# A change to a kernel

A Trainium2 kernel in raw Bass. Each change is traced through the code before it is run; then its result is given, and at the end why.

## The inputs

The reference program's inputs, by name, type and shape:

~~~text
x: float32 [625, 768]
src: int32 [10000]
dst: int32 [10000]
edge_type_34: int32 [10000]
edge_type_8: int32 [10000]
L0_gnn_W1: float32 [8, 768, 768]
L0_gnn_root1: float32 [768, 768]
L0_gnn_b1: float32 [768]
L0_gnn_W2: float32 [8, 768, 768]
L0_gnn_root2: float32 [768, 768]
L0_gnn_b2: float32 [768]
L1_gnn_W_rel: float32 [34, 768, 768]
L1_gnn_W_root: float32 [768, 768]
L1_gnn_b_rgcn: float32 [768]
L1_gnn_W_gcn: float32 [768, 768]
L1_gnn_b_gcn: float32 [768]
L2_gnn_W1: float32 [768, 768]
L2_gnn_a_src1: float32 [8, 96]
L2_gnn_a_dst1: float32 [8, 96]
L2_gnn_b1: float32 [768]
L2_gnn_W2: float32 [768, 768]
L2_gnn_a_src2: float32 [1, 768]
L2_gnn_a_dst2: float32 [1, 768]
L2_gnn_b2: float32 [768]
L3_gnn_W: float32 [64, 64]
L3_gnn_attn_l: float32 [1, 12, 64]
L3_gnn_attn_r: float32 [1, 12, 64]
L3_gnn_W_res: float32 [64, 64]
~~~

## The kernel

This version passes the check below. Parts that the changes do not touch are left out, as marked.

~~~python
from contextlib import ExitStack
import concourse.bass as bass
from concourse import mybir
ALU = mybir.AluOpType
ACT = mybir.ActivationFunctionType
AX = mybir.AxisListType
F32 = mybir.dt.float32
F32R = mybir.dt.float32r
F16 = mybir.dt.float16
I32 = mybir.dt.int32
P = 128
N, D, E = 625, 768, 10000
NG = -(-N // P)
NP = NG * P
LAST = N - (NG - 1) * P
KT = D // P
HALF = D // 2
EP, EC = 125, 80
NT = 84
# ... lines 20 to 24 left out
TO = NG - TC
NVB = 8
# ... lines 27 to 32 stand in the diff
EPS = 1e-5
ds = bass.ds
def gnn_kernel(nc, a, out):
    ctx = ExitStack()
    with ctx:
        def sb(name, shape, dt=F32):
            return ctx.enter_context(nc.sbuf_tensor(name, shape, dt))
# ... lines 40 to 50 stand in the diff
                pass
        arena = sb("arena", [P, 6528 + GB * D])
        raw = arena[:, 0:4608].rearrange("p (b k n) -> p b k n", b=2, k=KT)
        ust = arena[:, 4608:6528].rearrange("p (g n) -> p g n", g=NG)
        gat = arena[:, 6528:6528 + GB * D].rearrange("p (b n) -> p b n", b=GB)
        ring = arena[:, 6528 - (RB - GB) * D:6528 + GB * D].rearrange("p (b n) -> p b n", b=RB)
# ... lines 57 to 61 left out
        rowD = arena[:, 8320:9600].rearrange("p (b n) -> p b n", b=2)
        mx_scr = [arena[:, o:o + NP] for o in (7040, 9600, 10240)]
# ... lines 64 to 70 stand in the diff
        CT = counts[:, 1]
        rad = counts[:].rearrange("p a g n -> p (a g n)").bitcast(F16)
        RC = 10
# ... lines 74 to 76 left out
        vec = sb("vec", [P, 2, D])
# ... lines 78 to 127 left out
        tab = sb("tab", [P, 4, NT])
# ... lines 129 to 135 left out
        wgt = sb("wgt", [P, 2, NT])
# ... lines 137 to 145 left out
        ov = sb("ov", [1, 2, NV + 1], I32)
        kinv = sb("kinv", [P, NG, 64])
        ident = sb("ident", [P, P])
        iota = sb("iota", [P, P + 2])
# ... lines 150 to 164 left out
        bd = arena[:, 8832:9088].rearrange("p (k n) -> p k n", k=2)
# ... lines 166 to 168 left out
        ps = ctx.enter_context(nc.psum_tensor("ps", [P, 8, 512], F32))
        psf = ps[:].rearrange("p b n -> p (b n)")
        U = nc.dram_tensor("U", [R1 * NP, D], F32, kind="Internal").ap()
        UMAIN = R1 * TO * P
        urow_d = nc.dram_tensor("urow_d", [R1 * NP, 1], F32, kind="Internal").ap()
        h_d = nc.dram_tensor("h_d", [NP, D], F32, kind="Internal").ap()
# ... lines 175 to 187 stand in the diff
        hc_in = [sem("hc_in0"), sem("hc_in1")]
        vw_in = [[sem(f"vw_in{k}{j}") for j in range(2)] for k in range(2)]
        v_st = [sem(f"v_st{j}") for j in range(2)]
        k_in = [sem("k_in0"), sem("k_in1")]
        g_in = [sem(f"g_in{b}") for b in range(RB)]
        A = [{m: sem(f"{m}_{n}") for m in ("al_ok row_tp row_cp row_st rs0 rd0 mx mx_ok cl_ok c_ok z_ok l_ok p_ok o_mm o_ev"
                                           + (" rs1 rd1 o_cp o_tp o_r" if n != 1 else "")).split()} for n in range(3)]
        FT_BANK = (0, 4, 6)
        HEADS = ((H2, C2), (1, D), (H3, C3))
        AL = [al_all[:, 0:NG * 4 * H].rearrange("p (g k h) -> p g k h", g=NG, k=4) for H, _ in HEADS]
        Q_C1, Q_C2 = 0, 2 * (R0 + 1)
        Q_L1 = 2 * Q_C2
# ... lines 200 to 202 left out
        Q_REL = Q_L1 + 2
# ... lines 204 to 206 left out
        ST_C1, ST_C2, ST_L1 = 0, 2 * R0, 4 * R0
        def terms(b):
# ... lines 209 to 214 stand in the diff
            if i is None:
                return [r for n in range(5) for r in lists_at(k, None, 5 * j + n)]
            return [R1 // 2 * k + r for r in sides_at(R1 // 2, i)]
# ... lines 218 to 220 left out
        def each_further(eng, n_ov, steps):
            with eng.Fori(0, NV // NVB) as b:
                with eng.If(b * NVB < n_ov):
                    with eng.Fori(0, NVB // 2) as i:
                        for k in range(2):
                            c = b * NVB + i * 2 + k
                            with eng.If(c < n_ov):
                                steps(c, k, b * (NVB // 2) + i)
        def sums(c0, g=None):
            if g is None:
                return ps[:, 0:NG, :] if c0 == 0 else psf[:, 512 * NG:512 * NG + 256 * NG].rearrange("p (g n) -> p g n", g=NG)
# ... lines 232 to 240 stand in the diff
                for i in range(2):
                    sp.dma_start(w64[:, k, 64 * i:64 * i + 64], a[name]).then_inc(S["w64_in"], 16)
            def load(it, o, src):
                sp.wait_ge(S["w_lo"], o + 2 * it + 1)
# ... lines 245 to 249 left out
            def store(it, o, r, hf):
                for g in range(NG):
                    sp.wait_ge(S["evac"], 5 * (o + 2 * it) + g + 3)
                    sp.dma_start(U[ds(r * NP + g * P, P), hf * HALF:(hf + 1) * HALF], ust[:, g, :]).then_inc(u_st[g], 16)
            def phase(Wr, root, o, nr, after):
                def pair(it):
                    for j in range(2):
                        load(it, o + 2 + j, rel(Wr, it + 1, j))
                        store(it, o + j, it, j)
                        f = 2 * it + j + (0 if o == Q_C1 else ZN // 2)
                        sp.dma_start(U[ds(f * ZR + R0 * NP, ZR), :].rearrange("r (c n) -> (r c) n", n=256).rearrange("(t p) n -> p t n", p=96),
                                     z16[0:96].bitcast(F32).unsqueeze(1).to_broadcast([96, ZR * D // 256 // 96, 256])
# ... lines 262 to 272 stand in the diff
                    sp.wait_ge(S["key_ok"], 1)
                    sp.dma_start(urow_d.rearrange("(r n) o -> r (n o)", n=NP), urow).then_inc(S["urow_st"], 16)
                    lo = NT // 18 + 1
                with sp.Fori(lo, nr - 1) as it:
                    pair(it)
# ... lines 278 to 282 left out
            def vector(name, v):
                if v >= 2:
                    sp.wait_ge(S["vec_ok"], v - 1)
# ... lines 286 to 290 left out
                sp.dma_start(vec[:, v % 2, :], src.partition_broadcast(P)).then_inc(v_in[v % 2], 16)
# ... lines 292 to 338 left out
            def attention(n, v, bias):
# ... lines 340 to 349 left out
                def pair(it):
                    for j in range(2):
                        sp.wait_ge(s["row_cp"], 2 * (2 * it + j) + 2)
                        spread(rows_d[n, ds(2 * it + j + 2, 1), :], j, rowS, s[f"rs{j}"])
                    for j in range(2):
                        sp.wait_ge(s["z_ok"], 5 * (2 * it + j) + 5)
                        spread(rows_d[n, ds(2 * it + j + 2 + H, 1), :], j, rowD, s[f"rd{j}"])
# ... lines 357 to 367 left out
            attention(1, 9, "L2_gnn_b2")
            vector("L3_gnn_attn_l", 10)
# ... lines 370 to 389 stand in the diff
                               pattern=[[1, EP]], channel_multiplier=-1).then_inc(S["consts"], 1)
            pool.memset(ones[:], 1.0).then_inc(S["consts"], 1)
            pool.memset(z16[:], 0.0).then_inc(S["consts"], 1)
            pool.memset(zer[:], 0.0).then_inc(S["consts"], 1)
            pool.iota(iota[:], [[1, P + 2]], base=0, channel_multiplier=0, allow_small_or_imprecise_dtypes=True).then_inc(S["consts"], 1)
            pool.iota(iota16[:], [[1, NP + 1]], base=0, channel_multiplier=0, allow_small_or_imprecise_dtypes=True).then_inc(S["consts"], 1)
            pool.iota(iota128[:], [[P, EC]], base=0, channel_multiplier=0, allow_small_or_imprecise_dtypes=True).then_inc(S["consts"], 1)
            def indices(table, it, j, k):
                pool.tensor_copy(ixb[:, j:j + GB], ix[:, table, ds(GU * it + j, GB)]).then_inc(S["pool_idx"], 1)
                pool.wait_ge(S["pool_idx"], NT // GB * k + 2 * it + j // GB + 1)
                pool.sem_inc(S["pool_nop"], 1)
            def gathers(phase):
                table = (0, 0, 3)[phase]
                for t in range(NT):
                    pool.wait_ge(S["agg_pe"], NT * phase + t + 1)
                    b = (NT * phase + t) % RB
                    pool.indirect_dma_start(out=ring[:, b, :], out_offset=None, in_=U[0:NP * (R0, R0, R1)[phase], :],
                                            in_offset=bass.IndirectOffsetOnAxis(ap=ix[:, table, t:t + 1], axis=0)).then_inc(g_in[b], 16)
            pool.wait_ge(S["srt_tab"], 1)
            pool.wait_ge(S["kinv_st"], 16)
            with pool.Fori(0, NT // GU) as it:
                for j in range(GU):
                    if j % GB == 0:
                        pool.wait_ge(S["w_done"], 2 * it + j // GB + 1)
                        indices(2, it, j, 0)
                    pool.indirect_dma_start(out=kgat[:, j, :], out_offset=None, in_=kinv_d,
                                            in_offset=bass.IndirectOffsetOnAxis(ap=ixb[:, j:j + 1], axis=0)).then_inc(k_in[j // GB], 16)
            pool.wait_ge(S["w_done"], NT // GB + 2)
# ... lines 418 to 424 stand in the diff
            pool.wait_ge(S["l_ix"], 1)
            pool.wait_ge(S["h_st"], 16)
            pool.wait_ge(S["hT_tp"], 3 * KT)
            pool.wait_ge(S["urow_st"], 16)
            def urow_out(b):
                pool.wait_ge(k_in[b % 2], 16 * GB * (NT // GU + b // 2 + 1))
                pool.tensor_copy(ix[:, 3, GB * b:GB * (b + 1)], urow_g[:, GB * (b % 2):GB * (b % 2 + 1)]).then_inc(S["urow_ok"], 1)
            for b in range(R1 // 2):
# ... lines 433 to 438 left out
                if b == 0:
                    pool.wait_ge(S["l_ix"], 2)
                    pool.indirect_dma_start(out=h[:, 2 * TC, :], out_offset=None, in_=h_d,
                                            in_offset=bass.IndirectOffsetOnAxis(ap=vidx[:], axis=0)).then_inc(S["v_in"], 16)
# ... lines 443 to 456 left out
                    pool.sem_inc(S["pool_nop"], 1)
# ... lines 458 to 465 left out
                pool.sem_inc(S["pool_nop"], 1)
            gathers(2)
        @block.scalar
        def _(act):
            cp, rl = ACT.Copy, ACT.Relu
            def split(it, o):
                act.wait_ge(w_in[o % 2], 16 * (it + o // 2 + 1))
                act.wait_ge(S["steps"], 5 * (o + 2 * it) + 5)
                act.activation(w_hi[:, o % 2], raw[:, o % 2], cp).then_inc(S["w_hi"], 1)
            def evac(it, o, g, dst, stored):
                s = 5 * (o + 2 * it) + g
                act.wait_ge(S["steps"], s + 11)
                if stored is not None:
                    act.wait_ge(u_st[g], stored)
                act.activation(dst, ps[:, (o + g) % 2, 0:HALF] if len(dst.shape) == 2 else
                               ps[:, (o + g) % 2, 0:HALF].rearrange("p (h c) -> p h c", h=dst.shape[1]), cp).then_inc(S["evac"], 1)
            def ln(i):
                act.wait_ge(S["ln_var"], i + 1)
                act.activation(std[:], var[:], ACT.Sqrt).then_inc(S["ln_std"], 1)
            def transpose(k, fn):
                for kt in range(KT):
                    act.wait_ge(S["hT_tp"], KT * k + kt + 1)
                    b = 2 * (kt % 2)
                    act.activation(hT_hi[:, kt, :], psf[:, 512 * b:512 * b + NP], fn).then_inc(S["hT_hi"], 1)
            def phase(o, nr, st):
                def pair(it, first=False):
                    for j in range(2):
                        split(it, o + j + 1)
                        for g in range(NG):
                            evac(it, o + j, g, ust[:, g, :], None if first and j == 0 else 16 * (st + 2 * it + j))
                lo = 0
                if st == 0:
                    pair(0, True)
# ... lines 499 to 508 stand in the diff
            def further_hi(k, q, j):
                act.wait_ge(vw_in[k][j], 16 * q + 16)
                act.activation(w_hi[:, j], raw_v[k][:, j], cp).then_inc(S["v_hi"], 1)
# ... lines 512 to 516 left out
            def relations(o, st):
# ... lines 518 to 523 left out
                def pair(it, last):
                    for rr in range(2):
                        for j in range(2):
                            end = last and rr == 1
                            if not (end and j == 1):
                                act.wait_ge(w_in[1 - j], 16 * (2 * it + rr + j + Q_REL // 2 + 1))
                                act.wait_ge(S["steps"], S_REL + 4 * TC * it + TC * (2 * rr + j) + 10)
                                act.activation(w_hi[:, 1 - j], raw[:, 1 - j], cp).then_inc(S["w_hi"], 1)
                            else:
                                further_part(0)
                                act.wait_ge(S["steps"], S_REL + 4 * TC * it + TC * (2 * rr + j) + 10)
                                further_hi(0, 0, 0)
                            for g in range(TC):
                                k = TC * (2 * rr + j) + g
                                act.wait_ge(S["steps"], S_REL + 4 * TC * it + k + 11)
                                act.wait_ge(u_st[TC * j + g], 16 * (2 * it + rr + st))
                                act.activation(ust[:, TC * j + g, :], ps[:, g, 0:HALF], cp).then_inc(S["evac"], 1)
                                if TC * j + g < 3 and not end:
                                    hc_part(it + rr, 1 - rr, TC * j + g)
# ... lines 543 to 550 left out
                act.sem_inc(S["evac"], S_SKIP)
            def further():
# ... lines 553 to 555 left out
                act.wait_ge(S["ov_ok"], 1)
                n_ov = act.value_load(ov[0:1, 0, NV:NV + 1], min_val=0, max_val=NV)
                def tile(c, m, q):
                    r = act.value_load(ov[0:1, 0, ds(c, 1)], min_val=0, max_val=R1 - 1)
                    k = act.value_load(ov[0:1, 1, ds(c, 1)], min_val=0, max_val=TO - 1)
                    for j in range(2):
                        act.wait_ge(S["v_mm"], 2 * c + j + 1)
                        act.wait_ge(v_st[j], 16 * c + 16)
                        act.activation(ust[:, j, :], ps[:, 4 + j, 0:HALF], cp).then_inc(S["v_ev"], 1)
# ... lines 565 to 567 left out
                    for j in range(2):
                        act.wait_ge(S["v_ev"], 2 * c + j + 3)
                        act.dma_start(U[ds(r * (TO * P) + k * P, P), j * HALF:(j + 1) * HALF], ust[:, j, :]).then_inc(v_st[j], 16)
                    with act.If(c + 1 < n_ov):
                        further_part(c + 1)
# ... lines 573 to 579 stand in the diff
            ln(0)
# ... lines 581 to 592 stand in the diff
                act.activation(CT[:, s, :], psf[:, 512 * b:512 * b + NP], cp).then_inc(S["ct_cp"], 1)
            act.wait_ge(S["deg_ok"], 1)
            act.activation(std[:], deg[:], ACT.Sqrt).then_inc(S["deg_sq"], 1)
            transpose(3, cp)
# ... lines 597 to 608 left out
            def logs(n):
                if n == 0:
                    act.wait_ge(S["ct_ln"], 1)
                for t in range(NG):
                    act.activation(cl_hi[:, t, :], CT[:, t, :], cp).then_inc(S["cl_hi"], 1)
            def rows(n):
# ... lines 615 to 623 left out
            def tiles_(n, out_tile):
                H, s = HEADS[n][0], A[n]
                def z(it, i):
# ... lines 627 to 630 left out
                    act.activation(zt[:, t, :], rowD[:, j % 2, :], rl,
                                   bias=AL[n][:, t, 3, ds(2 * it + j, 1)], scale=0.8).then_inc(s["z_ok"], 1)
                def e(it, i):
# ... lines 634 to 636 left out
                    act.activation(out_tile(i % 2, i % NG), zt[:, i % NG, :], ACT.Exp,
                                   bias=AL[n][:, i % NG, 2, ds(2 * it + i // NG, 1)]).then_inc(s["p_ok"], 1)
# ... lines 639 to 703 left out
        def _(dve):
            n_chain = [0]
            def link(ins):
                n_chain[0] += 1
                ins.then_inc(S["chain"], 1)
                dve.wait_ge(S["chain"], n_chain[0])
# ... lines 710 to 720 left out
                dve.tensor_scalar(var[:], mv[:, :, 1], EPS, None, ALU.add).then_inc(S["ln_var"], 1)
# ... lines 722 to 726 left out
            def transpose(k, relu):
                for kt in range(KT):
                    dve.wait_ge(S["hT_hi"], KT * k + kt + 1)
                    b = 2 * (kt % 2)
                    src, hi = psf[:, 512 * b:512 * b + NP], hT_hi[:, kt, :].bitcast(F32)
                    if relu:
                        dve.scalar_tensor_tensor(hT_lo[:, kt, :], src, 0.0, hi, ALU.max, ALU.subtract).then_inc(S["hT_lo"], 1)
                    else:
                        dve.tensor_tensor(hT_lo[:, kt, :], src, hi, ALU.subtract).then_inc(S["hT_lo"], 1)
            def split(it, o):
                dve.wait_ge(S["w_hi"], o + 2 * it + 1)
                dve.tensor_tensor(w_lo[:, o % 2], raw[:, o % 2], w_hi[:, o % 2].bitcast(F32), ALU.subtract).then_inc(S["w_lo"], 1)
            def sort(between):
# ... lines 740 to 772 left out
                for s in range(EC // RC):
                    b, c0 = s % 2, s * RC
# ... lines 775 to 815 left out
            def weigh(it, j):
                kg = kgat[:, GB * j:GB * (j + 1), :]
                t = ds(GU * it + GB * j, GB)
                dve.wait_ge(k_in[j], 16 * GB * it + 16 * GB)
                dve.tensor_tensor(kg, kg, oh_r[:, t, :], ALU.mult).then_inc(S["w_pr"], 1)
                dve.wait_ge(S["w_pr"], 2 * it + j + 1)
                dve.tensor_reduce(wgt[:, 0, t], kg[:, :, 0:R0], AX.X, ALU.add)
                dve.tensor_reduce(wgt[:, 1, t], kg[:, :, R0:R0 + R1], AX.X, ALU.add).then_inc(S["w_done"], 1)
            def c_side(part):
                def side(it, stride, o):
                    t = o + stride * it
                    dve.wait_ge(S["c_pe"], NT * part + t + 1)
                    one_hot_dst(o % 2, t)
                    if part == 0:
                        dve.tensor_scalar(oh_rr[:, o % 2, :], iota16[:, 0:R1], tab[:, 3, ds(t, 1)], None, ALU.is_equal)
                    n = NP if part == 0 else CW
# ... lines 832 to 845 stand in the diff
                link(dve.tensor_scalar(has[:, 512:NP], ps[0:R1, 2, CW:CW + NP - 512], 1.0, None, ALU.min))
                link(dve.tensor_tensor_scan(rank, has, has, 0.0, ALU.add, ALU.max))
                dve.tensor_tensor(key, rank, has, ALU.mult)
                link(dve.tensor_scalar(urow, rank, float(TC * P), ubase[0:R1, 1:2], ALU.is_gt, ALU.mult))
                link(dve.scalar_tensor_tensor(urow, rank, ubase[0:R1, 0:1], urow, ALU.add, ALU.add))
                dve.sem_inc(S["key_ok"], 1)
# ... lines 852 to 858 left out
            def further_list():
                link(dve.tensor_tensor_scan(ov_f[:, 1, :], ov_f[:, 0, :], ov_f[:, 0, :], 0.0, ALU.add, ALU.max))
                link(dve.tensor_tensor(ov_cmp, ov_f[:, 1, :].unsqueeze(1).to_broadcast([1, NV, TO * R1]),
                                       iota[0:1, 0:NV].unsqueeze(2).to_broadcast([1, NV, TO * R1]), ALU.is_le))
                place, rel = ov_f[:, 2, 0:NV], ov_f[:, 3, 0:NV]
                link(dve.tensor_reduce(rel, ov_cmp, AX.X, ALU.add))
                link(dve.tensor_scalar(place, rel, float(R1), None, ALU.is_ge))
                link(dve.scalar_tensor_tensor(place, rel, 2.0 * R1, place, ALU.is_ge, ALU.add))
                link(dve.scalar_tensor_tensor(rel, place, -float(R1), rel, ALU.mult, ALU.add))
                dve.tensor_scalar(ov[:, 0, 0:NV], rel, float(R1 - 1), None, ALU.min)
                dve.tensor_copy(ov[:, 1, 0:NV], place)
                dve.tensor_copy(ov[:, 0, NV:NV + 1], ov_f[:, 1, TO * R1 - 1:TO * R1]).then_inc(S["ov_ok"], 1)
# ... lines 871 to 879 left out
            def bias(o, v, j):
                if j == 0:
                    dve.wait_ge(v_in[v % 2], 16 * (v // 2 + 1))
                dve.wait_ge(S["evac"], 5 * (o + j + 1) + 2)
                rh = R[:, :, j * HALF:(j + 1) * HALF]
                return dve.tensor_tensor(rh, rh, vec[:, v % 2, j * HALF:(j + 1) * HALF].unsqueeze(1).to_broadcast([P, NG, HALF]), ALU.add)
# ... lines 886 to 891 left out
            def further_index(c):
                dve.wait_ge(S["l_pe"], R1 + c + 3)
                dve.tensor_copy(vidx[:], ps[:, 6, CW:CW + 1]).then_inc(S["l_ix"], 1)
            def further_lo(c, k, j):
                dve.wait_ge(S["v_hi"], 2 * c + j + 1)
                dve.tensor_tensor(w_lo[:, j], raw_v[k][:, j], w_hi[:, j].bitcast(F32), ALU.subtract).then_inc(S["v_lo"], 1)
            def further_part(c):
                for i in range(2):
                    dve.wait_ge(S["hc_hi"], 3 * R1 + 2 * c + i + 1)
                    dve.scalar_tensor_tensor(hv_lo[:, 3 * i:3 * i + 3, :], ps[:, 2 + i, 0:HALF].rearrange("p (k n) -> p k n", n=P), 0.0,
# ... lines 902 to 907 stand in the diff
                split(0, o + 2)
                for i in range(3):
                    hc_part(0, 0, i)
                bias(o, v, 1).then_inc(S["vec_ok"], 1)
                dve.wait_ge(S["vec_ok"], v + 1)
                for t in range(LEAD):
                    side(0, stride, t)
                def pair(it, sides, last=False):
                    for rr in range(2):
                        for j in range(2):
                            end = last and rr == 1
                            if not (end and j == 1):
                                dve.wait_ge(S["w_hi"], Q_REL + 4 * it + 2 * rr + j + 2)
                                dve.tensor_tensor(w_lo[:, 1 - j], raw[:, 1 - j], w_hi[:, 1 - j].bitcast(F32), ALU.subtract).then_inc(S["w_lo"], 1)
                            else:
                                further_part(0)
                                further_lo(0, 0, 0)
                            for g in range(TC):
                                if TC * j + g < 3 and not end:
                                    hc_part(it + rr, 1 - rr, TC * j + g)
                                if sides:
                                    for t in sides_at(stride, TC * (2 * rr + j) + g, 4 * TC):
                                        if not (isinstance(it, int) and stride * it + t + LEAD >= NT):
                                            side(it, stride, t + LEAD)
# ... lines 932 to 952 left out
            def phase(o, nr, v, stride=0, side=None):
# ... lines 954 to 956 left out
                def pair(it, sides):
                    for j in range(2):
                        split(it, o + j + 1)
                        if sides:
                            for i in range(5 * j, 5 * j + 5):
                                for t in sides_at(stride, i):
                                    ahead(it, t)
                lo = 0
                if side:
# ... lines 966 to 982 left out
                    lo = nr
                    dve.wait_ge(S["l_pe"], R1 + 2)
                    dve.tensor_copy(lidx[:], ps[:, 7, 0:TC * R1]).then_inc(S["l_ix"], 1)
                if o == Q_C1:
                    split(0, o + 1)
# ... lines 988 to 1002 stand in the diff
                if lo < nr:
                    with dve.Fori(lo, nr) as it:
# ... lines 1005 to 1036 stand in the diff
                    r = slice(64 * i, 64 * i + 64)
                    ins = dve.tensor_copy(bd[r, k, r], ps[r, 4, 64 * k:64 * k + 64])
            link(ins)
            link(dve.tensor_copy(bd_hi[:], bd[:]))
# ... lines 1041 to 1059 stand in the diff
            dve.sem_inc(S["deg_ok"], 1)
            dve.wait_ge(S["ct_tp"], NG)
            dve.tensor_scalar(C, C, 0.0, NEG, ALU.is_equal, ALU.mult)
# ... lines 1063 to 1068 left out
            dve.wait_ge(v_in[1], 32)
            dve.tensor_tensor(x[:], x[:], vec[:, 1, :].unsqueeze(1).to_broadcast([P, NG, D]), ALU.add).then_inc(S["vec_ok"], 1)
            dve.wait_ge(S["vec_ok"], 4)
            dve.wait_ge(S["evac"], 5 * (Q_GCN + 2) + 2)
            for g in range(NG):
                dve.tensor_scalar(R[:, g, 0:D], R[:, g, 0:D], dinv[:, g:g + 1], None, ALU.mult).then_inc(S["gcn_y"], 1)
# ... lines 1075 to 1109 left out
                dve.sem_inc(S["vec_ok"], 2)
# ... lines 1111 to 1131 left out
                    dve.sem_inc(S["dve_nop"], 1)
# ... lines 1133 to 1142 left out
                    dve.sem_inc(S["dve_nop"], 1)
# ... lines 1144 to 1168 left out
            def all_heads(n, put, steps, beside=None):
                H = HEADS[n][0]
                def pair(it, first, last):
                    for i in range(2 * NG):
                        logits(n, it, i)
                        if i % NG < 3 and not last:
                            maximum(n, it + 1, i // NG, ((0, 1), (2, 3), (4,))[i % NG])
                        if i == 3 and not first:
                            head_out(n, it - 1, 1, put, steps)
                        if i == NG + 3:
                            head_out(n, it, 0, put, steps)
# ... lines 1180 to 1199 left out
                dve.sem_inc(S["dve_nop"], 1)
                link(dve.tensor_tensor(h[:, :, c], h[:, :, c], vec[:, 0, c].unsqueeze(1).to_broadcast([P, NG, HALF]), ALU.add))
                dve.tensor_scalar(R[:, :, c], h[:, :, c], 0.0, None, ALU.min).then_inc(S["elu_m"], 1)
# ... lines 1203 to 1207 left out
                dve.scalar_tensor_tensor(h[:, :, c], R[:, :, c], -1.0, h[:, :, c], ALU.add, ALU.add).then_inc(S["elu_v"], 1)
# ... lines 1209 to 1212 left out
            dve.sem_inc(S["vec_ok"], 1)
# ... lines 1214 to 1229 left out
            dve.sem_inc(S["vec_ok"], 1)
# ... lines 1231 to 1259 left out
        def _(pe):
# ... lines 1261 to 1270 left out
            def step(it, o, g):
                s = 5 * (o + 2 * it) + g
                if g == 0:
                    pe.wait_ge(S["w_lo"], o + 2 * it + 3)
                pe.wait_ge(S["evac"], s + 1)
                acc = ps[:, (o + g) % 2, 0:HALF]
                product(acc, (hT_hi, hT_lo), o % 2, slice(P * g, P * (g + 1))).then_inc(S["steps"], 1)
# ... lines 1278 to 1284 left out
            def clear(i, banks):
                if i:
                    pe.wait_ge(S["acc_out"], i)
# ... lines 1288 to 1291 left out
            def c_side(part):
                def side(it, stride, o):
                    t = o + stride * it
                    g = group(it, stride, o)
                    pe.wait_ge(S["c_oh"], NT * part + t + 1)
                    b = o % 2
                    if part == 0:
                        pe.matmul(ps[0:R1, 7, :], oh_rr[:, b, :], oh_s[:, b, 0:512], start=False, stop=True, skip_group_check=True)
                        pe.matmul(ps[0:R1, 2, CW:CW + NP - 512], oh_rr[:, b, :], oh_s[:, b, 512:NP], start=False, stop=True, skip_group_check=True)
# ... lines 1301 to 1319 stand in the diff
                    for c in range(RC):
                        ins = pe.matmul(ps[:, 5, 0:4 * NT], oh_lo[0:EP, s % 2, c, :], val_hi[0:EP, s % 2, c].rearrange("p v n -> p (v n)"),
# ... lines 1322 to 1324 left out
            def count_side(it, stride, o):
                t = stride * it + o
                g = group(it, stride, o)
                pe.matmul(ps[:, 6, ds(g * 64, R0 + R1)], oh_all[:, ds(t, 1), :].rearrange("p t n -> p (t n)"),
                          oh_r[:, ds(t, 1), :].rearrange("p t n -> p (t n)"), start=False, stop=True, skip_group_check=True)
            def phase(o, nr, stride=0, side=None):
                def pair(it, sides):
                    for j in range(2):
                        for g in range(NG):
                            step(it, o + j, g)
                            if sides:
                                for t in sides_at(stride, 5 * j + g):
                                    if not (isinstance(it, int) and stride * it + t >= NT):
                                        side(it, stride, t)
# ... lines 1339 to 1353 left out
                if o == Q_C1:
                    pair(0, False)
                    def steps(k0, k1):
                        for k in range(k0, k1):
                            step(0, o + 2 + k // NG, k % NG)
                    n = EC // RC
                    sort(lambda k: steps(3 * k // 2, 3 * (k + 1) // 2))
                    steps(3 * n // 2, 4 * NG)
# ... lines 1362 to 1380 stand in the diff
                for g in range(NG):
                    pe.transpose(ps[:, 3, R1 * g:R1 * (g + 1)], key[:, P * g:P * (g + 1)], ident[0:R1, 0:R1])
# ... lines 1383 to 1391 left out
            def product(acc, part, j, kt_rows):
                n = 0
                for kt in range(KT):
                    hi, lo = (t[:, kt, kt_rows] for t in part)
# ... lines 1396 to 1411 left out
            def relations(stride, side):
                def hc_part(it, j, i):
# ... lines 1414 to 1416 left out
                    for k in range(2):
                        kt = 2 * i + k
# ... lines 1419 to 1430 left out
                def pair(it, sides, last=False):
# ... lines 1432 to 1455 left out
                pe.wait_ge(S["evac"], S_REL + 2 * TC * R1 + 2)
                pe.sem_inc(S["steps"], S_SKIP)
            def further():
                n_ov = pe.value_load(ov[0:1, 0, NV:NV + 1], min_val=0, max_val=NV)
                def tile(c, m, q):
                    further_index(c + 1)
                    pe.wait_ge(S["hc_lo"], 3 * R1 + 2 * c + 3)
                    for j in range(2):
                        pe.wait_ge(S["v_lo"], 2 * c + j + 3)
                        product(ps[:, 4 + j, 0:HALF], (hv_hi, hv_lo), j, slice(0, P)).then_inc(S["v_mm"], 1)
# ... lines 1466 to 1469 left out
                pe.wait_ge(S["l_ix"], n_ov + 2)
            pe.sem_inc(S["l_pe"], 2)
            pe.sem_inc(S["hc_tp"], 6)
            pe.sem_inc(S["v_ev"], 2)
# ... lines 1474 to 1480 stand in the diff
            for k in range(2):
                ins = pe.transpose(ps[:, 4, 64 * k:64 * k + 64], w64[:, k, :], ident[0:64, 0:64])
            ins.then_inc(S["bd_tp"], 1)
# ... lines 1484 to 1486 left out
            pe.wait_ge(S["hT_lo"], KT)
            phase(Q_C1, R0)
            messages(0, Q_C2, 0)
            pe.wait_ge(S["acc_out"], 1)
            transpose(1)
            pe.wait_ge(S["hT_lo"], 2 * KT)
            clear(1, range(2, 8))
            phase(Q_C2, R0, 18, c_side(0))
            pe.wait_ge(S["l_ix"], 1)
            messages(1, Q_L1, 2)
            pe.wait_ge(S["ln_h"], 2 * NG)
            transpose(2)
            pe.wait_ge(S["hT_lo"], 3 * KT)
# ... lines 1500 to 1518 left out
            for i in range(2 * NG):
# ... lines 1520 to 1522 left out
                acc = ps[:, 2 + i % 2, 0:HALF]
# ... lines 1524 to 1532 left out
            def rows(n):
# ... lines 1534 to 1658 left out
~~~

## The check

Each version is built for the chip and then run in the instruction-level simulator with its race detector on. The run must end, and the outputs must be finite and agree with the reference within bounds. A version can fail by a data race, a semaphore race, a deadlock, NaN or inf, wrong values, a read of memory that it has not written, or a refusal by the build. The simulator fills memory that was never written with NaN and refuses most reads of bytes that still belong to an earlier tile. The race detector takes semaphore waits and drains, with what follows from them, as order. Queue order serves between TensorE's matmuls and transposes, except in the row-tile case below; on another engine it does not order a compute instruction's write after an earlier compute instruction's read, whatever the distance. It also counts as data races, when nothing orders them, two engines on one PSUM bank and 32-partition quadrant, reads included; two matmuls from different row tiles of one tiling mode into one bank and quadrant; and two Pool instructions in which different Q7 cores both read or both write the same 16 partitions, the cores being counted from each operand's start partition. A wait on an engine's compute instruction covers its earlier compute instructions. Most reads of SBUF or PSUM bytes last written under another tensor's name are refused, padding included.

## Change 1, to the kernel above

~~~diff
--- before.py
+++ after.py
@@ -27,6 +27,8 @@
 NV = -(-(E // 171) // NVB) * NVB
 GB = 6
 RB = 8
+TW = 2
+NW = NT // TW
 MB = 4
 GU = 2 * GB
 CW = NP // 2
@@ -40,11 +42,13 @@
         def sem(name):
             return ctx.enter_context(nc.semaphore(name))
         x = sb("x", [P, NG, D])
-        h = sb("h", [P, NG, D])
         hT_hi = sb("hT_hi", [P, KT, NP], F32R)
         hT_lo = sb("hT_lo", [P, KT, NP], F32R)
         w_hi = sb("w_hi", [P, 2, KT, HALF], F32R)
         w_lo = sb("w_lo", [P, 2, KT, HALF], F32R)
+        with nc.sbuf_tensor("msg", [P, 2, MB, D], F32R) as msg:
+            pass
+        h = sb("h", [P, NG, D])
         R = sb("R", [P, NG, 780])
         with nc.sbuf_tensor("arena_head", [P, 1280], F32):
             with nc.sbuf_tensor("mrow", [P, 2, NP], F32R) as mrow:
@@ -64,7 +68,13 @@
         with nc.sbuf_tensor("ident_r", [P, P], F32R) as ident_r:
             with nc.sbuf_tensor("ones_r", [P, P], F32R) as ones_r:
                 pass
+        with nc.sbuf_tensor("onehot_r", [P, MB, P], F32R) as onehot_r:
+            pass
         onehot = sb("onehot", [P, MB, P])
+        late_hi, late_lo = (t[:].rearrange("p k n -> p (k n)")[:, 0:MB * D].rearrange("p (b n) -> p b n", b=MB)
+                            for t in (hT_hi, hT_lo))
+        def parts_of(ph):
+            return (late_hi, late_lo) if ph == 2 else (msg[:, 0], msg[:, 1])
         cl_hi, cl_lo = (t[:].rearrange("p j k n -> p (j k n)")[:, 0:NG * NP].rearrange("p (g n) -> p g n", g=NG) for t in (w_hi, w_lo))
         counts = sb("counts", [P, 2, NG, NP])
         C = counts[:, 0]
@@ -175,13 +185,13 @@
         kinv_d = nc.dram_tensor("kinv_d", [NP, R0 + R1], F32, kind="Internal").ap()
         rows_d = nc.dram_tensor("rows_d", [3, 2 * H3, NP], F32, kind="Internal").ap()
         S = {n: sem(n) for n in (
-            "x_in edges_in dve_nop w64_in consts vec_ok ln_var ln_std ln_h hT_tp hT_hi hT_lo "
-            "w_hi w_lo steps evac pool_idx pool_nop msg_oh agg_pe acc_out "
+            "x_dma edges_in dve_nop w64_in consts vec_ok ln_var ln_std ln_h hT_tp hT_hi hT_lo "
+            "w_hi w_lo steps evac pool_idx pool_nop msg_oh msg_hi msg_lo agg_pe acc_out "
             "srt_rs srt_ps srt_rhs srt_mm srt_tab cnt_oh cnt_pe k_inv kinv_st w_pr w_done "
             "key_ok key_tp ov_ok urow_st urow_ok u_zero l_oh l_pe l_ix h_st hc_tp hc_hi hc_lo "
             "v_in v_hi v_lo v_mm v_ev "
             "c_oh c_pe ct_tp ct_cp deg_ok deg_sq gcn_y gcn_mm gcn_ev x_ok ln_c ln_cc ct_ln cl_hi "
-            "elu_v elu_m elu_e bd_z bd_tp bd_ok ft_mm ft_ev chain out_st").split()}
+            "elu_v elu_m elu_e bd_tp bd_ok ft_mm ft_ev chain").split()}
         w_in = [sem("w_in0"), sem("w_in1")]
         v_in = [sem("v_in0"), sem("v_in1")]
         u_st = [sem(f"u_st{g}") for g in range(NG)]
@@ -209,6 +219,8 @@
             return ps[:, 4 * b:4 * b + 2, 0:NP // 2]
         block = ctx.enter_context(nc.Block())
         LEAD = 2
+        ROOT_T = 48
+        NG_GAP = 8
         def sides_at(stride, i, n=10):
             return list(range(stride * i // n, stride * (i + 1) // n))
         def lists_at(k, j=None, i=None):
@@ -232,9 +244,9 @@
             return psf[:, ds(512 * g, 512)] if c0 == 0 else psf[:, ds(512 * NG + 256 * g, 256)]
         @block.sync
         def _(sp):
-            sp.dma_start(x[:, 0:NG - 1, :], a["x"][0:(NG - 1) * P, :].rearrange("(g p) d -> p g d", p=P)).then_inc(S["x_in"], 16)
+            sp.dma_start(x[:, 0:NG - 1, :], a["x"][0:(NG - 1) * P, :].rearrange("(g p) d -> p g d", p=P)).then_inc(S["x_dma"], 16)
             sp.wait_ge(S["consts"], 1)
-            sp.dma_start(x[0:LAST, NG - 1, :], a["x"][(NG - 1) * P:N, :]).then_inc(S["x_in"], 16)
+            sp.dma_start(x[0:LAST, NG - 1, :], a["x"][(NG - 1) * P:N, :]).then_inc(S["x_dma"], 16)
             for k, name in enumerate(("src", "dst", "edge_type_8", "edge_type_34")):
                 sp.dma_start(e_i[:, k, :], a[name].rearrange("(p c) -> p c", c=EC)).then_inc(S["edges_in"], 16)
             for k, name in enumerate(("L3_gnn_W", "L3_gnn_W_res")):
@@ -262,11 +274,11 @@
                                      ).then_inc(S["u_zero"], 16)
                 lo = 0
                 if o == Q_C1:
-                    with sp.Fori(0, 5) as it:
+                    with sp.Fori(0, 4) as it:
                         pair(it)
                     sp.wait_ge(S["k_inv"], 1)
                     sp.dma_start(kinv_d.rearrange("(g p) r -> p g r", p=P), kinv[:, :, 0:R0 + R1]).then_inc(S["kinv_st"], 16)
-                    lo = 5
+                    lo = 4
                 if o == Q_C2:
                     with sp.Fori(0, NT // 18 + 1) as it:
                         pair(it)
@@ -370,20 +382,20 @@
             vector("L3_gnn_attn_r", 11)
             attention(2, None, None)
             sp.wait_ge(S["x_ok"], 1)
-            sp.dma_start(out[0:(NG - 1) * P, :].rearrange("(g p) d -> p g d", p=P), x[:, 0:NG - 1, :]).then_inc(S["out_st"], 16)
-            sp.dma_start(out[(NG - 1) * P:N, :], x[0:LAST, NG - 1, :]).then_inc(S["out_st"], 16)
-            sp.wait_ge(S["out_st"], 32)
+            sp.dma_start(out[0:(NG - 1) * P, :].rearrange("(g p) d -> p g d", p=P), x[:, 0:NG - 1, :]).then_inc(S["x_dma"], 16)
+            sp.dma_start(out[(NG - 1) * P:N, :], x[0:LAST, NG - 1, :]).then_inc(S["x_dma"], 16)
+            sp.wait_ge(S["x_dma"], 64)
         @block.gpsimd
         def _(pool):
             pool.memset(x[:, NG - 1, :], 0.0).then_inc(S["consts"], 1)
             pool.memset(ident[:], 0.0).then_inc(S["consts"], 1)
             pool.memset(below[:], 1.0).then_inc(S["consts"], 1)
-            pool.memset(bd[:], 0.0).then_inc(S["bd_z"], 1)
+            pool.memset(bd[:], 0.0).then_inc(S["consts"], 1)
             pool.iota(ubase[:, 0:1], [[1, 1]], base=UMAIN - 1, channel_multiplier=TC * P, allow_small_or_imprecise_dtypes=True).then_inc(S["consts"], 1)
             pool.iota(ubase[:, 1:2], [[1, 1]], base=-UMAIN - TC * P, channel_multiplier=(TO - TC) * P,
                       allow_small_or_imprecise_dtypes=True).then_inc(S["consts"], 1)
             pool.iota(nid[:], [[P, NG]], base=0, channel_multiplier=1, allow_small_or_imprecise_dtypes=True).then_inc(S["consts"], 1)
-            pool.wait_ge(S["consts"], 6)
+            pool.wait_ge(S["consts"], 7)
             pool.affine_select(out=ident[:], in_=ident[:], compare_op=ALU.not_equal, fill=1.0, base=0,
                                pattern=[[-1, P]], channel_multiplier=1).then_inc(S["consts"], 1)
             pool.affine_select(out=below[:], in_=below[:], compare_op=ALU.is_gt, fill=0.0, base=0,
@@ -418,7 +430,7 @@
             for g in range(NG):
                 pool.wait_ge(u_st[g], 16 * (ST_C1 + 2 * R0))
             gathers(0)
-            pool.wait_ge(S["ov_ok"], 1)
+            pool.wait_ge(S["l_ix"], 1)
             for g in range(NG):
                 pool.wait_ge(u_st[g], 16 * (ST_C2 + 2 * R0))
             gathers(1)
@@ -499,10 +511,7 @@
                     lo = 1
                 with act.Fori(lo, nr) as it:
                     pair(it)
-                for j in range(2):
-                    split(0, o + 2 * nr + j + 1)
-                    for g in range(NG):
-                        evac(0, o + 2 * nr + j, g, R[:, g, j * HALF:(j + 1) * HALF], None)
+                split(0, o + 2 * nr + 1)
             def hc_part(it, j, i):
                 act.wait_ge(S["hc_tp"], 6 * it + 3 * j + i + 7)
                 act.activation(hc[j][0][:, 2 * i:2 * i + 2, :], ps[:, 7, :].rearrange("p (k n) -> p k n", k=2), rl).then_inc(S["hc_hi"], 1)
@@ -573,7 +582,21 @@
                         further_hi(1 - m, q + m, 1)
                 each_further(act, n_ov, tile)
                 split(0, Q_GCN)
-            act.wait_ge(S["consts"], 14)
+            def messages(ph, t0=0, t1=NT):
+                for t in range(t0, t1):
+                    if t % TW == TW - 1:
+                        n = NT * ph + t
+                        act.wait_ge(g_in[n % RB], 16 * (n // RB + 1))
+                        act.wait_ge(S["agg_pe"], n + 1 + RB - TW * MB)
+                        act.activation(parts_of(ph)[0][:, t // TW % MB, :], ring[:, n % RB, :], cp,
+                                       scale=wgt[:, ph // 2, t:t + 1]).then_inc(S["msg_hi"], 1)
+            def messages_root(ph, q):
+                messages(ph, 0, ROOT_T)
+                split(0, q)
+                messages(ph, ROOT_T)
+                act.wait_ge(S["evac"], 5 * (q - 2) + 2)
+                act.sem_inc(S["evac"], 2 * NG)
+            act.wait_ge(S["consts"], 15)
             act.sem_inc(S["evac"], 2)
             for j in range(2):
                 act.sem_inc(v_st[j], 16)
@@ -581,12 +604,16 @@
             split(0, 0)
             transpose(0, rl)
             phase(Q_C1, R0, ST_C1)
+            act.wait_ge(S["w_done"], NT // GB + 2)
+            messages_root(0, Q_C2)
             transpose(1, rl)
             phase(Q_C2, R0, ST_C2)
+            messages_root(1, Q_L1)
             ln(1)
             transpose(2, rl)
             relations(Q_L1, ST_L1)
             further()
+            messages(2)
             for s in range(NG):
                 act.wait_ge(S["ct_tp"], s + 1)
                 b = 4 + 2 * (s % 2)
@@ -832,14 +859,31 @@
                     dve.tensor_scalar(oh_s[:, o % 2, 0:n], iota16[:, 1 + CW * part:1 + CW * part + n], tab[:, 0, ds(t, 1)],
                                       None, ALU.is_equal).then_inc(S["c_oh"], 1)
                 return side
-            def messages(ph):
-                with dve.Fori(0, NT // GU) as it:
-                    for o in range(GU):
-                        t = o + GU * it
-                        b = o % MB
-                        dve.wait_ge(S["agg_pe"], NT * ph + t + 1 + RB - MB)
-                        dve.tensor_scalar(onehot[:, b, :], iota[:, 1:P + 1], tab[:, 1, ds(t, 1)], wgt[:, ph // 2, ds(t, 1)],
+            def messages(ph, t0=0, t1=NT):
+                hi, lo = parts_of(ph)
+                def low(t):
+                    k = NW * ph + t // TW
+                    b = t // TW % MB
+                    dve.wait_ge(S["msg_hi"], k + 1)
+                    dve.scalar_tensor_tensor(lo[:, b, :], ring[:, (NT * ph + t) % RB, :], wgt[:, ph // 2, t:t + 1],
+                                             hi[:, b, :].bitcast(F32), ALU.mult, ALU.subtract).then_inc(S["msg_lo"], 1)
+                for t in range(t0, t1):
+                    b = t % MB
+                    dve.wait_ge(S["agg_pe"], NT * ph + t + 1 + RB - MB)
+                    if t % TW == TW - 1:
+                        dve.tensor_scalar(onehot_r[:, b, :], iota[:, 1:P + 1], tab[:, 1, t:t + 1], None,
+                                          ALU.is_equal).then_inc(S["msg_oh"], 1)
+                    else:
+                        dve.tensor_scalar(onehot[:, b, :], iota[:, 1:P + 1], tab[:, 1, t:t + 1], wgt[:, ph // 2, t:t + 1],
                                           ALU.is_equal, ALU.mult).then_inc(S["msg_oh"], 1)
+                    if t % TW == 0 and t > t0:
+                        low(t - 1)
+                if t1 % TW == 0:
+                    low(t1 - 1)
+            def messages_root(ph, q):
+                messages(ph, 0, ROOT_T)
+                split(0, q)
+                messages(ph, ROOT_T)
             def sources():
                 dve.wait_ge(S["c_pe"], NT + 2)
                 dve.tensor_scalar(has[:, 0:512], ps[0:R1, 7, :], 1.0, None, ALU.min)
@@ -902,6 +946,8 @@
                                              hv_hi[:, 3 * i:3 * i + 3, :].bitcast(F32), ALU.max, ALU.subtract).then_inc(S["hc_lo"], 1)
             def relations(o, v, stride, side):
                 split(0, o + 1)
+                further_list()
+                dve.wait_ge(S["ov_ok"], 1)
                 further_one_hot(0)
                 further_index(0)
                 bias(o, v, 0)
@@ -988,15 +1034,17 @@
                     sort(lambda k: split(0, o + 2 + k))
                     one_hots(lambda: split(0, o + 5))
                     split(0, o + 6)
-                    with dve.Fori(3, 5) as it:
-                        pair(it, False)
+                    pair(3, False)
                     counted()
-                    lo = 5 + NT // GU // 2
-                    with dve.Fori(5, lo) as it:
+                    lo = 4 + NT // GU // 2
+                    with dve.Fori(4, lo) as it:
                         for j in range(2):
                             split(it, o + j + 1)
                             for k in range(2):
-                                weigh(2 * it - 10 + j, k)
+                                weigh(2 * it - 8 + j, k)
+                    for it in range(lo, nr):
+                        pair(it, False)
+                    lo = nr
                     for k in range(2):
                         weigh(NT // GU - 1, k)
                     dve.wait_ge(S["w_done"], NT // GB + 2)
@@ -1005,32 +1053,38 @@
                         pair(it, False)
                 split(0, o + 2 * nr + 1)
                 if side:
-                    further_list()
-                split(0, o + 2 * nr + 2)
-                bias(o + 2 * nr, v, 0)
-                bias(o + 2 * nr, v, 1).then_inc(S["vec_ok"], 1)
-                dve.wait_ge(S["vec_ok"], v + 1)
+                    dve.wait_ge(v_in[v % 2], 16 * (v // 2 + 1))
+                    dve.tensor_tensor(x[:], x[:], vec[:, v % 2, :].unsqueeze(1).to_broadcast([P, NG, D]), ALU.add).then_inc(S["vec_ok"], 1)
+                    dve.wait_ge(S["vec_ok"], v + 1)
             def counts_out(part):
                 dve.wait_ge(S["c_pe"], NT * (part + 1) + 2)
                 dve.tensor_copy(C[:, :, CW * part:CW * (part + 1)], ps[:, 2:2 + NG, 0:CW]).then_inc(S["acc_out"], 1)
-            def sums_out(ph, into_x):
+            def sums_out(ph):
                 dve.wait_ge(S["agg_pe"], NT * (ph + 1) + RB)
+                if ph < 2:
+                    dve.wait_ge(S["steps"], 5 * (Q_C2, Q_L1)[ph] + 10)
+                if ph == 0:
+                    dve.wait_ge(v_in[0], 16)
                 for c0, c1 in ((0, 512), (512, D)):
-                    ins = dve.tensor_tensor((R if into_x else h)[:, :, c0:c1], R[:, :, c0:c1], sums(c0), ALU.add)
-                if into_x:
-                    link(ins)
-                    ins = dve.tensor_tensor(x[:], x[:], R[:, :, 0:D], ALU.add)
+                    if ph == 0:
+                        ins = dve.tensor_tensor(h[:, :, c0:c1], vec[:, 0, c0:c1].unsqueeze(1).to_broadcast([P, NG, c1 - c0]), sums(c0), ALU.add)
+                    elif ph == 1:
+                        ins = dve.tensor_tensor(x[:, :, c0:c1], x[:, :, c0:c1], sums(c0), ALU.add)
+                    else:
+                        ins = dve.tensor_tensor(h[:, :, c0:c1], R[:, :, c0:c1], sums(c0), ALU.add)
                 ins.then_inc(S["acc_out"], 1)
-            dve.wait_ge(S["consts"], 14)
+                if ph == 0:
+                    dve.wait_ge(S["acc_out"], 1)
+                    dve.sem_inc(S["vec_ok"], 1)
+            dve.wait_ge(S["consts"], 15)
             dve.sem_inc(S["w_lo"], 2)
             dve.sem_inc(S["w_done"], 2)
             dve.sem_inc(S["hc_lo"], 1)
             dve.sem_inc(S["v_lo"], 2)
-            dve.wait_ge(S["x_in"], 32)
+            dve.wait_ge(S["x_dma"], 32)
             ln(0)
             split(0, 0)
             transpose(0, True)
-            dve.wait_ge(S["bd_z"], 1)
             dve.wait_ge(S["bd_tp"], 1)
             for k in range(2):
                 for i in range(2):
@@ -1041,19 +1095,19 @@
             link(dve.tensor_tensor(bd_lo[:], bd[:], bd_hi[:].bitcast(F32), ALU.subtract))
             dve.sem_inc(S["bd_ok"], 1)
             phase(Q_C1, R0, 0)
-            messages(0)
-            sums_out(0, False)
+            messages_root(0, Q_C2)
+            sums_out(0)
             transpose(1, True)
             phase(Q_C2, R0, 1, 18, c_side(0))
-            messages(1)
-            sums_out(1, True)
+            messages_root(1, Q_L1)
+            sums_out(1)
             dve.wait_ge(S["acc_out"], 3)
             ln(1)
             transpose(2, True)
             relations(Q_L1, 2, 6, c_side(1))
             further()
             messages(2)
-            sums_out(2, False)
+            sums_out(2)
             dve.wait_ge(S["acc_out"], 5)
             link(dve.tensor_reduce(deg[:], C, AX.X, ALU.add))
             link(dve.tensor_scalar(deg[:], deg[:], 1.0, None, ALU.add))
@@ -1301,19 +1355,43 @@
                     pe.matmul(bank(g, CW), oh_d[:, b, :], oh_s[:, b, 0:CW], start=False, stop=True, skip_group_check=True).then_inc(S["c_pe"], 1)
                 return side
             def messages(ph, q, i):
-                pe.wait_ge(S["evac"], 5 * q + 2)
+                def root(j, g):
+                    if g == 0:
+                        pe.wait_ge(S["w_lo"], q - 2 + j + 3)
+                    rows = slice(P * g, P * (g + 1))
+                    for kt in range(KT):
+                        for l, w in ((hT_hi, w_hi), (hT_hi, w_lo), (hT_lo, w_hi)):
+                            for c0, c1 in (((0, HALF),), ((HALF, 512), (512, D)))[j]:
+                                acc = psf[:, 512 * g + c0:512 * g + c1] if c0 < 512 else psf[:, 512 * NG + 256 * g:512 * NG + 256 * (g + 1)]
+                                ins = pe.matmul(acc, l[:, kt, rows], w[:, j, kt, c0 - j * HALF:c1 - j * HALF], start=False,
+                                                stop=kt == KT - 1, skip_group_check=True)
+                    ins.then_inc(S["steps"], 1)
+                pe.wait_ge(S["evac"], 5 * (q if ph == 2 else q - 2) + 2)
                 clear(i, range(8))
+                if ph < 2:
+                    for g in range(2):
+                        root(0, g)
                 for it in range(NT // GU):
                     for o in range(GU):
                         b = o % MB
                         g = group(it, GU, o)
                         pe.wait_ge(S["msg_oh"], NT * ph + o + GU * it + 1)
                         n = NT * ph + GU * it + o
-                        pe.wait_ge(g_in[n % RB], 16 * (n // RB + 1))
-                        for c0, c1 in ((0, 512), (512, D)):
-                            ins = pe.matmul(sums(c0, g), onehot[:, b, :], ring[:, n % RB, c0:c1], start=False,
-                                            stop=True, skip_group_check=True)
+                        t = GU * it + o
+                        if t % TW == TW - 1:
+                            pe.wait_ge(S["msg_lo"], NW * ph + t // TW + 1)
+                            for k, part in enumerate(parts_of(ph)):
+                                for c0, c1 in ((0, 512), (512, D)):
+                                    ins = pe.matmul(sums(c0, g), onehot_r[:, b, :], part[:, t // TW % MB, c0:c1], start=False,
+                                                    stop=k == 1, skip_group_check=True)
+                        else:
+                            pe.wait_ge(g_in[n % RB], 16 * (n // RB + 1))
+                            for c0, c1 in ((0, 512), (512, D)):
+                                ins = pe.matmul(sums(c0, g), onehot[:, b, :], ring[:, n % RB, c0:c1], start=False,
+                                                stop=True, skip_group_check=True)
                         ins.then_inc(S["agg_pe"], 1)
+                        if ph < 2 and t % NG_GAP == NG_GAP - 1 and t // NG_GAP < 2 * NG - 2:
+                            root((t // NG_GAP + 2) // NG, (t // NG_GAP + 2) % NG)
             def sort(beside):
                 for s in range(EC // RC):
                     pe.wait_ge(S["srt_rhs"], s + 1)
@@ -1362,19 +1440,15 @@
                     pe.wait_ge(S["srt_tab"], 1)
                     pe.wait_ge(S["cnt_oh"], 1)
                     pe.matmul(ps[:, 6, :], z16[:, 0:P], z16[:], start=True, stop=True)
-                    with pe.Fori(0, 2) as it:
-                        for i in range(2 * NG):
-                            step(it, o + 6 + i // NG, i % NG)
-                            for t in sides_at(NT // 2, i):
-                                count_side(it, NT // 2, t)
+                    for i in range(2 * NG):
+                        step(0, o + 6 + i // NG, i % NG)
+                        for t in sides_at(NT, i):
+                            count_side(0, NT, t)
                     pe.matmul(ps[:, 7, :], z16[:, 0:P], z16[:], start=True, stop=True).then_inc(S["cnt_pe"], 1)
-                    lo = 5
+                    lo = 4
                 if lo < nr:
                     with pe.Fori(lo, nr) as it:
                         pair(it, False)
-                for j in range(2):
-                    for g in range(NG):
-                        step(0, o + 2 * nr + j, g)
             def keys():
                 pe.wait_ge(S["key_ok"], 1)
                 pe.wait_ge(S["acc_out"], 2)
@@ -1474,7 +1548,7 @@
             pe.sem_inc(S["steps"], 10)
             pe.sem_inc(S["c_pe"], 2)
             pe.sem_inc(S["agg_pe"], RB)
-            pe.wait_ge(S["consts"], 14)
+            pe.wait_ge(S["consts"], 15)
             pe.wait_ge(S["ln_h"], NG)
             transpose(0)
             pe.wait_ge(S["w64_in"], 64)
~~~

### Trace

1. Hunks in order.
- Constants TW=2, NW=42. `h` moves behind the weights and shares its base with `msg` [P,2,4,768]; `onehot_r` shares its base with `onehot`; `late_hi/late_lo` view hT.
- Semaphores: `x_in`/`out_st` become `x_dma`, `bd_z` becomes `consts`, and `msg_hi`, `msg_lo` are new.
- Sync: kinv store after 4 trips; output wait is 64. Pool: consts 7, `l_ix` before gathers(1).
- ACT: root evacuations are gone, `messages`/`messages_root` are new, consts 15.
- DVE: split messages, `further_list` moved into relations, weigh from trip 4, x bias and sums_out rewritten.
- PE: root products inside messages, count loop 10 steps, `lo = 4`.

2. Space and names. msg is 2*4*768*4 = 24576 B; h (15360 B) plus R (15600 B) cover it, so nothing grows. late_* needs 3072 of 3840 elements. Three semaphores go and three arrive. In `messages`, `onehot_r` is written and read only for odd t (b = 1, 3), `onehot` only for even t (b = 0, 2), so there no byte is read under the other name.

3. Constants. Seven Pool instructions precede `pool.wait_ge(S["consts"], 7)`: x, ident, below, bd, two ubase, nid. The total 15 is the old 14 plus bd, and DVE waits for 15 before copying into bd. For `x_dma`, two loads give 32 and two stores bring it to 64.

4. Does moving the count break phase C1? With R0 = 8, PE does indices 0,1, then 2..5, then `step(0, o + 6 + i // NG, ...)` for 6 and 7 with all 84 count tiles, then lo=4 (index 8). DVE splits through 6, `pair(3)` splits 7 and 8, then `counted()`. Index 7 needs w_lo 10, which split 7 gives. Sync trips 0..3 load indices 2..9 and store 0..7; store 7 needs PE index 7 and ACT's split 8, whose weights trip 3 loads. `k_inv` therefore arrives, and no cycle forms.

5. Weigh: trips 4,5,6 give `weigh(2 * it - 8 + j, k)` for 0..5; `pair(7)` splits 15 and 16, and weigh(6) follows. w_done = 2+14 = 16 = NT//GB+2. Pool at its trip 6 waits for 13 and 14, met by weigh 5. ACT also waits for 16 before it reads wgt.

6. Evac and steps accounts. Evac starts at 2; at the end of C1 it is 5*(q-2)+2 = 82 with q = 18, which PE awaits before clearing the banks. ACT waits for the same and adds 10, giving 5q+2 = 92; the next step, s = 90, needs 91. Steps start at 10; the ten roots bring 90 to 100 = 5q+10, which sums_out awaits. Phase 1 has q = 36 and the same arithmetic.

7. Roots against splits. root(0,0) and root(0,1) run before the loop; t=7,15,23 give (0,2)..(0,4), t=31 gives (1,0), t=63 gives (1,4). root(0,0) needs w_lo q+1 (split q-2, last pair); root(1,0) needs q+2 (split q-1, phase end). `split(0, q)` overwrites slot 0 after steps 5q+5, reached at t=23. ACT and DVE meet it at t=48, so PE can get there first. If slot 0 were overwritten early, the results would change, but `act.wait_ge(S["steps"], 5 * (o + 2 * it) + 5)` prevents this.

8. Root addresses. j=0 writes columns 0:384 of bank g. j=1 writes 384:512 of bank g and 256 columns at 512*5+256*g. Each piece stays in one bank. All use start=False after clear and add into the message sums. Before clear(0), PE has consumed splits later than `counted()`, so DVE's reads of banks 5 and 6 are over. Before clear(2), PE waits for acc_out 2 and l_ix 1.

9. Message slots. For odd n, ACT waits for g_in and for agg_pe n+1. agg_pe starts at 8, so message n-8 is complete, the previous user of slot t//2%4. DVE's low waits for msg_hi and inherits both facts; PE waits for msg_lo. First: t=1, k=0, b=0. Middle: t=47, low(47) is issued at the end of the first half; at t=48 `t > t0` is false, so it is not repeated. Last: low(83), msg_lo = 42. DVE's one-hot at t waits for n+5, message n-4, which does not need the pending low(t-1): no cycle.

10. Ring reuse. Pool waits for agg_pe n+1 before refilling; PE's message followed msg_lo, so the ACT and DVE ring reads are finished too. At phase changes, slot 0 of phase 1 was last used at t=81 while agg_pe 86 proves only message 77. The g_in wait closes this: that gather follows all C2 stores, hence PE work after messages(0).

11. For messages(0), h is last read by PE transpose before the phase that produces the gathers; ACT's msg write follows g_in. `sums_out(0)` writes h after agg_pe 92, after every msg read. R is no longer used in C1 or C2 on printed lines. In phase 2 late_* overwrites hT only after U stores downstream of PE's hT reads.

12. Values. sums_out(0) gives h = vec0 + root + messages, as before. In phase 1, x first gains vec1, then the sums. vec_ok reaches 1 after `dve.wait_ge(S["acc_out"], 1)` and 2 with the x addition; vector 2's wait for 1 protects vec slot 0. Odd tiles use an exact 0/1 f32r one-hot and a hi/lo split of the weighted row: finite and close. The added ACT scale is a [P,1] SBUF operand, which ScalarE takes. DVE low has two SBUF tensors in the same start quadrant.

13. `further_list` moved. Do readers of ov still follow it? `dve.wait_ge(S["ov_ok"], 1)` stands before further_index(0), so Pool's l_ix 2 and PE's later hc_lo waits follow; ACT waits for ov_ok itself. The placement of ov_f and ov_cmp is left out; the old `ov_ok` wait before gathers(1) hints at ring storage, but this stays open. Split(0, o+1) before it needs load q+1, whose w_lo threshold is met at phase end.

14. Weighing: no printed line yields a fault. The riskiest access is ACT's write of msg over the bytes of h, closed by `act.wait_ge(g_in[n % RB], ...)` with the agg_pe wait. The residual risk is the unseen placement of ov_f/ov_cmp. The forecast is a pass.

Verdict before the run: it passes the check (chance of passing: 73 in 100).

### Result

The version passed the check.

## Why change 1 passed

A near version failed with a data race:

~~~text
RaceCondition: Single-core race (core 0)
READ(ov) without proper synchronization with prior op WRITE(ov) which is DVE instruction #933, but this READ is only synchronized with DVE instructions through #932.
Prior Instruction I-6657 : DVE TensorScalarPtr wait:S[chain]>=54 out=[dt.int32@ov_set:[[130, 1], [1, 64]]] in=[dt.float32@counts_set+6066:[[6400, 1], [1, 64]], 33] op0=AluOpType.min reverse0=False op1=AluOpType.bypass reverse1=False apply_transpose=False is_tensor_scalar_addr=False is_scalar_tensor_tensor=False is_tensor_tensor_scan=False negate_second_output=False 
Current Instruction I-6661 : DVE TensorLoad out=[R[DVE_tmp_load_ov_6660]] in=[dt.int32@ov_set:[[130, 1], [1, 1]]] 
~~~

From that version to this one:

~~~diff
--- before.py
+++ after.py
@@ -948,4 +948,5 @@
                 split(0, o + 1)
                 further_list()
+                dve.wait_ge(S["ov_ok"], 1)
                 further_one_hot(0)
                 further_index(0)
~~~

The easiest place to break is the moved `further_list()`. Its `link(...)` calls each wait on `chain`, but its last three writes to `ov` are unlinked; only the third carries `.then_inc(S["ov_ok"], 1)`. A DVE read of `ov` follows almost at once. In this version `dve.wait_ge(S["ov_ok"], 1)` stands before `further_one_hot(0)`, and by the check's statement a wait on an engine's compute instruction covers its earlier compute instructions, so all three writes are covered.

The near version lacks exactly that line. The message names the pair: I-6657, the `ALU.min` write `dve.tensor_scalar(ov[:, 0, 0:NV], ...)`, against I-6661, a DVE TensorLoad from `ov`. The read is ordered only through instruction #932; the write is #933. `chain>=54` sits on the write and proves only what precedes it. The TensorLoad's source line is left out; it is likely in `further_one_hot(0)`.

In the old place, `further_list()` was followed by a split and `bias(...)`, then `dve.wait_ge(S["vec_ok"], v + 1)`, a wait on a later DVE instruction that covered the same writes.

The deciding rule comes from the check and the message: DVE queue order alone does not cover this read after write. The Trainium skill's VectorE page also asks for a semaphore on a same-engine read after write.

On a chip. No chip run of this version is shown, and a pass in the simulator leaves that open.

The trace in hindsight. The forecast was right. Step 13 decided it, but only in part. It quoted the `ov_ok` wait and checked Pool, PE and ACT, yet left out DVE's own read of `ov`, the pair in the near version's message. Its "hints at ring storage" is false for `ov_f`: the message places `rel`, a part of `ov_f`, at `counts_set+6066`, while `ring` lies in `arena`. That settles `ov_f`; the place of `ov_cmp` is not named, though the passing run shows no conflict. Step 11 leaned on lines left out for the last readers of h and R. The counts in steps 3 to 10 recount correctly: consts 7, w_done 16, evac 82 to 92, steps 90 to 100, agg_pe 86 proving message 77.

To carry over. When a block that writes a small table is moved next to its reader on the same VectorE queue, look for a wait after the last unlinked write, and include register loads by that same engine among the readers.
